# A change to a kernel

A Trainium2 kernel in raw Bass. Each change is traced through the code before it is run; then its result is given, and at the end why.

## The inputs

The reference program's inputs, by name, type and shape:

~~~text
r_dense_features: float32 [512, 128]
ids: int32 [512, 26]
tbl_0: float32 [1000, 128]
tbl_1: float32 [12500, 128]
tbl_2: float32 [1250, 128]
tbl_3: float32 [1000, 128]
tbl_4: float32 [1000, 128]
tbl_5: float32 [1000, 128]
tbl_6: float32 [125000, 128]
tbl_7: float32 [1000, 128]
tbl_8: float32 [1250, 128]
tbl_9: float32 [12500, 128]
tbl_10: float32 [1250, 128]
tbl_11: float32 [1000, 128]
tbl_12: float32 [12500, 128]
tbl_13: float32 [12500, 128]
tbl_14: float32 [12500, 128]
tbl_15: float32 [1000, 128]
tbl_16: float32 [12500, 128]
tbl_17: float32 [1000, 128]
tbl_18: float32 [1000, 128]
tbl_19: float32 [1000, 128]
tbl_20: float32 [12500, 128]
tbl_21: float32 [1000, 128]
tbl_22: float32 [1250, 128]
tbl_23: float32 [1250, 128]
tbl_24: float32 [1250, 128]
tbl_25: float32 [1250, 128]
W_top1: float32 [607, 512]
b_top1: float32 [512]
W_top2: float32 [512, 256]
b_top2: float32 [256]
W_top3: float32 [256, 1]
~~~

## The kernel

This version passes the check below.

~~~python
import itertools
from contextlib import ExitStack
import concourse.bass as bass
from concourse import mybir
BATCH = 512
FEATURES = 26
DIM = 128
TILE = 128
TILES = BATCH // TILE
HIDDEN1 = 512
HIDDEN2 = 256
SLOT_PITCH = 32
ONEHOT_TABLES = [0, 3, 4, 5, 7, 11, 15, 17, 18, 19, 21]
ONEHOT_ROWS = 1000
ROW_CHUNKS = 8
ROW_PARTS = ONEHOT_ROWS // ROW_CHUNKS
ROW_PIECES = [(0, 112), (112, ROW_PARTS)]
TABLE_BUFFERS = 3
ID_ROWS = 32
IDS_AHEAD = 2
SLOTS = FEATURES + 1
GATHERED_TABLES = [f for f in range(FEATURES) if f not in ONEHOT_TABLES]
N_ONEHOT = len(ONEHOT_TABLES)
N_GATHERED = len(GATHERED_TABLES)
DENSE_SLOT = N_ONEHOT
FIRST_GATHERED_SLOT = N_ONEHOT + 1
SLOT_FEATURE = ONEHOT_TABLES + [FEATURES] + GATHERED_TABLES
PAIR_CHUNKS = 5
FULL_COPIES = [(0, 0, 0, 1), (1, 0, 17, 1), (2, 0, 5, 1), (3, 0, 22, 1)]
PAIR_COPIES = [(q, c, a, step, PAIR_CHUNKS, SLOTS) for q, c, a, step in FULL_COPIES]
PAIR_COPIES += [(2, 0, 11, 1, 5, 18), (3, 0, 7, 1, 4, 10), (1, 2, 4, 2, 2, 7), (0, 4, 16, 1, 1, 13)]
def dlrm_tower(nc, gather_ids, onehot_ids, spread, tables, dense_t, w_pairs, w_dense, small, w2, identity,
               out):
    F32, I32 = mybir.dt.float32, mybir.dt.int32
    F16, F32R = mybir.dt.float16, mybir.dt.float32r
    ALU, ACT = mybir.AluOpType, mybir.ActivationFunctionType
    BATCH_T = 4
    BATCHES = -(-N_GATHERED // BATCH_T)
    BATCH_SIZE = [min(BATCH_T, N_GATHERED - BATCH_T * b) for b in range(BATCHES)]
    GROUP = 4
    GROUPS = TILE // GROUP
    WARMING = 30
    CHUNKS1 = HIDDEN1 // 128
    CHUNKS2 = HIDDEN2 // 128
    BANK_BLOCKS = CHUNKS1 - 1
    ctx = ExitStack()
    with ctx:
        def sb(name, shape, dt=F32):
            return ctx.enter_context(nc.sbuf_tensor(name, shape, dt))
        def pb(name, shape):
            return ctx.enter_context(nc.psum_tensor(name, shape, F32))
        def sem(name):
            return ctx.enter_context(nc.semaphore(name))
        gather_idx = sb("gather_idx", [128, TILES, N_GATHERED], I32)
        rows = sb("rows", [128, 2, N_GATHERED, DIM])
        embT = sb("embT", [128, BATCH, SLOT_PITCH])
        pairs = sb("pairs", [128, 2, PAIR_CHUNKS, TILE])
        ident = sb("ident", [128, 128])
        ids_i = sb("ids_i", [ID_ROWS, BATCH], I32)
        ids_f = sb("ids_f", [128, BATCH], F16)
        spread_f = sb("spread_f", [128, N_ONEHOT, ROW_PARTS], F16)
        ids_h = sb("ids_h", [ROW_PARTS, N_ONEHOT, BATCH], F16)
        warmed = sb("warmed", [128, 128], F16)
        zeros = sb("zeros", [128, 128], F16)
        table = sb("table", [ROW_PARTS, TABLE_BUFFERS, ROW_CHUNKS, DIM])
        high = sb("high", [ROW_PARTS, 2, ROW_CHUNKS, DIM], F32R)
        low = sb("low", [ROW_PARTS, 2, ROW_CHUNKS, DIM], F32R)
        onehot = sb("onehot", [ROW_PARTS, 2, ROW_CHUNKS, BATCH], F32R)
        denseT = sb("denseT", [128, BATCH])
        wp = sb("wp", [128, PAIR_CHUNKS, HIDDEN1])
        wd = sb("wd", [128, 2, HIDDEN1])
        w2s = sb("w2s", [128, CHUNKS1, HIDDEN2])
        smalls = sb("smalls", [128, CHUNKS1 + 2 * CHUNKS2])
        b1s, b2s = smalls[:, 0:CHUNKS1], smalls[:, CHUNKS1:CHUNKS1 + CHUNKS2]
        w3s = smalls[:, CHUNKS1 + CHUNKS2:CHUNKS1 + 2 * CHUNKS2]
        h1 = sb("h1", [128, 2, CHUNKS1, TILE])
        h2 = sb("h2", [128, 2, CHUNKS2, TILE])
        y = sb("y", [1, BATCH])
        turned = [pb(f"turned{i}", [128, BATCH_T, TILE]) for i in range(2)]
        dots = pb("dots", [128, GROUPS, SLOT_PITCH])
        mlp = [[pb(f"mlp{s}_{i}", [128, 512]) for i in range(2)] for s in range(2)]
        half = BATCH // SLOT_PITCH
        HALF_BATCH = BATCH // 2
        relative = [mlp[1][i] for i in range(2)]
        selected = [dots[:, half * i:half * (i + 1), :].rearrange("p a b -> p (a b)") for i in range(2)]
        gather_ids_loaded = sem("gather_ids_loaded")
        ident_loaded = sem("ident_loaded")
        spread_loaded = sem("spread_loaded")
        onehot_ids_loaded = sem("onehot_ids_loaded")
        first_loaded = [sem(f"first_loaded{i}") for i in range(2)]
        table_loaded = [sem(f"table_loaded{i}") for i in range(TABLE_BUFFERS)]
        mlp_loaded = sem("mlp_loaded")
        dense_loaded = sem("dense_loaded")
        gathered = [[sem(f"gathered{i}_{b}") for b in range(BATCHES)] for i in range(2)]
        zeros_ready = sem("zeros_ready")
        ids_padded = sem("ids_padded")
        spread_padded = sem("spread_padded")
        ids_converted = sem("ids_converted")
        ids_spread = sem("ids_spread")
        ids_relative = sem("ids_relative")
        high_ready = sem("high_ready")
        low_ready = sem("low_ready")
        onehot_ready = sem("onehot_ready")
        table_selected = sem("table_selected")
        table_placed = sem("table_placed")
        dense_placed = sem("dense_placed")
        weights_added = sem("weights_added")
        transposed = sem("transposed")
        batch_placed = [sem("batch_placed_act"), sem("batch_placed_dve")]
        pairs_zeroed = sem("pairs_zeroed")
        dots_done = sem("dots_done")
        pairs_copied = [sem("pairs_copied_act"), sem("pairs_copied_dve")]
        layer1_done = sem("layer1_done")
        h1_ready = [sem("h1_ready_act"), sem("h1_ready_dve")]
        layer2_done = sem("layer2_done")
        h2_ready = [sem("h2_ready_act"), sem("h2_ready_dve")]
        layer3_done = sem("layer3_done")
        y_ready = sem("y_ready")
        stored = sem("stored")
        HALF = ROW_CHUNKS // 2
        def parts(i):
            return [(0, HALF), (HALF, ROW_CHUNKS)] if i == 0 else [(0, ROW_CHUNKS)]
        def highs_to(i, chunk):
            return sum(len(parts(n)) for n in range(i)) + sum(first <= chunk for first, _ in parts(i))
        def lows_to(i, chunk):
            return 2 * i + 1 + chunk // HALF
        def loads_of(i):
            return i // TABLE_BUFFERS + (i % TABLE_BUFFERS > 0)
        NAMES = {"T": "table", "D": "dots", "B": "batch", "P": "dense", "L": "layer1", "M": "layer2", "Y": "layer3",
                 "X": "mixed"}
        STEPS = [(NAMES[w[0]], *map(int, w[1:].split("."))) for w in """
            T0 T1 B0.0 T2 B0.1 T3 T4 B0.2 T5 B0.3 T6 B1.0 T7 T8 B1.1 T9
            T10.0 B1.2 T10.1 T10.2 D0.0 T10.3 D0.1 T10.4 D0.2 P0 B1.3 B2.0 P1
            X0.0 B2.1 X0.1 B2.2 X0.2 X0.3 B2.3 M0
            X1.0 Y0 B3.0 X1.1 B3.1 X1.2 X1.3 P2 B3.2 M1 B3.3
            X2.0 Y1 X2.1 X2.2 X2.3 P3 M2
            L3 Y2 M3 Y3""".split()]
        def batch_no(t, b):
            return t * BATCHES + b
        def batch_placer(n):
            return 0 if n < 2 * BATCHES else n % 2
        def placed_by(engine, n):
            return sum(batch_placer(b) == engine for b in range(n))
        MLP_LOADS = [(smalls[:, :], small), (wd[:, :, :], w_dense), (w2s[:, :, :], w2)]
        MLP_LOADS += [(wp[:, c:last, :], w_pairs[:, c:last, :]) for c, last in ((0, 3), (3, PAIR_CHUNKS))]
        MLP_LOADED = 16 * len(MLP_LOADS)
        block = ctx.enter_context(nc.Block())
        @block.sync
        def _(sp):
            def load_rows(i, first, last, done):
                rows_of_part = tables[ONEHOT_TABLES[i]][:, :].rearrange("(p c) d -> p c d", c=ROW_CHUNKS)
                for a, b in ROW_PIECES:
                    sp.dma_start(table[a:b, i % TABLE_BUFFERS, first:last, :], rows_of_part[a:b, first:last, :]
                                 ).then_inc(done, 16)
            def load_table(i):
                if i >= TABLE_BUFFERS:
                    sp.wait_ge(low_ready, lows_to(i - TABLE_BUFFERS, ROW_CHUNKS - 1))
                load_rows(i, 0, ROW_CHUNKS, table_loaded[i % TABLE_BUFFERS])
            def load_weights(n):
                dst, src = MLP_LOADS[n]
                sp.dma_start(dst, src).then_inc(mlp_loaded, 16)
            sp.dma_start(gather_idx[:, :, :], gather_ids).then_inc(gather_ids_loaded, 16)
            for n, (first, last) in enumerate(parts(0)):
                load_rows(0, first, last, first_loaded[n])
            load_table(1)
            load_table(2)
            sp.dma_start(ident[:, :], identity).then_inc(ident_loaded, 16)
            load_table(3)
            load_table(4)
            sp.dma_start(denseT[:, :], dense_t).then_inc(dense_loaded, 16)
            load_table(5)
            for n in range(len(MLP_LOADS)):
                load_table(6 + n)
                load_weights(n)
            sp.wait_ge(y_ready, TILES)
            sp.dma_start(out, y[0:1, :]).then_inc(stored, 16)
            sp.wait_ge(stored, 16)
        @block.gpsimd
        def _(pool):
            for first, last in ((ID_ROWS, 64), (64, 128)):
                nc.gpsimd.memset(spread_f[first:last, :, :], 0.0).then_inc(spread_padded, 1)
            pool.wait_ge(gather_ids_loaded, 16)
            for t in range(TILES):
                for n in range(N_GATHERED):
                    b = n // BATCH_T
                    if t >= 2 and n % BATCH_T == 0:
                        pool.wait_ge(transposed, batch_no(t - 2, b) + 1)
                    pool.indirect_dma_start(
                        out=rows[:, t % 2, n, :], out_offset=None, in_=tables[GATHERED_TABLES[n]][:, :],
                        in_offset=bass.IndirectOffsetOnAxis(ap=gather_idx[:, t, n:n + 1], axis=0),
                    ).then_inc(gathered[t % 2][b], 16)
        def hidden(t, m):
            return mlp[t % 2][m // BANK_BLOCKS][:, (m % BANK_BLOCKS) * TILE:(m % BANK_BLOCKS + 1) * TILE]
        def place_batch(eng, copy, engine, t, b):
            eng.wait_ge(transposed, batch_no(t, b) + 1)
            n, s = BATCH_SIZE[b], FIRST_GATHERED_SLOT + BATCH_T * b
            bank = turned[batch_no(t, b) % 2]
            copy(embT[:, t * TILE:(t + 1) * TILE, s:s + n].rearrange("p b s -> p s b"),
                 bank[:, 0:n, :]).then_inc(batch_placed[engine], 1)
        COPIES = [[(j, copy) for j in groups for copy in PAIR_COPIES[0:4]] +
                  [(j, copy) for copy in PAIR_COPIES[4:] for j in groups] for groups in ((0, 1), (2, 3))]
        ALL = 2 * len(PAIR_COPIES)
        def copy_dots(eng, copy, engine, t, first, after):
            if first == 0:
                eng.wait_ge(dots_done, t + 1)
                if t == 0:
                    eng.wait_ge(pairs_zeroed, 1)
                if t >= 2:
                    eng.wait_ge(layer1_done, 2 * (t - 1))
            for n in range(first, after):
                j, (q, c, column, step, columns, height) = COPIES[engine][n]
                source = dots[32 * j:32 * j + height, :, column:column + step * (columns - 1) + 1:step]
                under = [k for k in range(n) if COPIES[engine][k][0] == j and COPIES[engine][k][1][0] == q]
                if under:
                    eng.wait_ge(pairs_copied[engine], ALL * t + under[-1] + 1)
                copy(pairs[32 * q:32 * q + height, t % 2, c:c + columns, GROUPS * j:GROUPS * (j + 1)],
                     source.rearrange("p g c -> p c g")).then_inc(pairs_copied[engine], 1)
        @block.scalar
        def _(act):
            def copy(dst, src):
                return nc.scalar.copy(dst, src)
            def relate_ids(i):
                act.wait_ge(ids_spread, i + 1)
                nc.scalar.copy(ids_h[:, i, :], relative[i % 2][0:ROW_PARTS, :]).then_inc(ids_relative, 1)
            def split_high(i):
                for n, (first, last) in enumerate(parts(i)):
                    if i == 0:
                        act.wait_ge(first_loaded[n], 16 * len(ROW_PIECES))
                    else:
                        act.wait_ge(table_loaded[i % TABLE_BUFFERS], 16 * len(ROW_PIECES) * loads_of(i))
                    if i >= 2:
                        act.wait_ge(table_selected, i - 1)
                    nc.scalar.copy(high[:, i % 2, first:last, :], table[:, i % TABLE_BUFFERS, first:last, :]
                                   ).then_inc(high_ready, 1)
            def step(kind, t, i=0):
                if kind == "table" and t < N_ONEHOT - 1:
                    if t + IDS_AHEAD < N_ONEHOT:
                        relate_ids(t + IDS_AHEAD)
                    if t + 2 < N_ONEHOT:
                        split_high(t + 2)
                    act.wait_ge(table_selected, t + 1)
                    nc.scalar.copy(embT[:, :, t], selected[t % 2]).then_inc(table_placed, 1)
                elif kind == "table" and i == 0:
                    act.wait_ge(table_selected, t + 1)
                    nc.scalar.copy(embT[:, 0:HALF_BATCH, t], selected[t % 2][:, 0:HALF_BATCH]).then_inc(table_placed, 1)
                elif kind == "table" and i == 4:
                    act.wait_ge(table_selected, t + 2)
                    nc.scalar.copy(embT[:, HALF_BATCH:BATCH, t], mlp[1][1][:, 0:HALF_BATCH]).then_inc(table_placed, 1)
                elif kind == "batch" and batch_placer(batch_no(t, i)) == 0:
                    place_batch(act, copy, 0, t, i)
                elif kind == "dots" and i == 2:
                    copy_dots(act, copy, 0, t, 0, ALL)
                elif kind == "layer1" or kind == "mixed" and i == CHUNKS1 - 1:
                    if kind == "mixed":
                        copy_dots(act, copy, 0, t + 1, 0, 2)
                    act.wait_ge(layer1_done, 2 * t + 1)
                    for m in range(BANK_BLOCKS):
                        last = nc.scalar.activation(h1[:, t % 2, m, :], hidden(t, m), ACT.Relu, bias=b1s[:, m:m + 1])
                    last.then_inc(h1_ready[0], 1)
                    if kind == "mixed":
                        copy_dots(act, copy, 0, t + 1, 2, ALL)
                elif kind == "layer2":
                    act.wait_ge(layer2_done, CHUNKS2 * t + 1)
                    nc.scalar.activation(h2[:, t % 2, 0, :], mlp[t % 2][0][:, 0:TILE], ACT.Relu,
                                         bias=b2s[:, 0:1]).then_inc(h2_ready[0], 1)
            act.dma_start(ids_i[:, :], onehot_ids).then_inc(onehot_ids_loaded, 16)
            act.dma_start(spread_f[0:ID_ROWS, :, :], spread).then_inc(spread_loaded, 16)
            act.wait_ge(zeros_ready, 1)
            nc.scalar.activation(warmed[:, :], zeros[:, :], ACT.Identity)
            act.wait_ge(onehot_ids_loaded, 16)
            nc.scalar.copy(ids_f[0:ID_ROWS, :], ids_i[:, :]).then_inc(ids_converted, 1)
            relate_ids(0)
            split_high(0)
            relate_ids(1)
            split_high(1)
            for s in STEPS:
                step(*s)
        @block.vector
        def _(dve):
            def copy(dst, src):
                return nc.vector.tensor_copy(dst, src)
            def make_onehot(i, first, last):
                if i >= 2:
                    dve.wait_ge(table_selected, i - 1)
                dve.wait_ge(ids_relative, i + 1)
                for c in range(first, last):
                    nc.vector.tensor_scalar(onehot[:, i % 2, c, :], ids_h[:, i, :], float(c),
                                            None, ALU.is_equal).then_inc(onehot_ready, 1)
            def split_low(i, n):
                first, last = HALF * n, HALF * (n + 1)
                dve.wait_ge(high_ready, highs_to(i, first))
                if i >= 2:
                    dve.wait_ge(table_selected, i - 1)
                nc.vector.tensor_tensor(low[:, i % 2, first:last, :], table[:, i % TABLE_BUFFERS, first:last, :],
                                        high[:, i % 2, first:last, :].bitcast(F32), ALU.subtract
                                        ).then_inc(low_ready, 1)
            def step(kind, t, i=0):
                if kind == "table":
                    if t + 1 < N_ONEHOT:
                        make_onehot(t + 1, 0, 2)
                        split_low(t + 1, 0)
                        make_onehot(t + 1, 2, HALF + 1)
                        split_low(t + 1, 1)
                        make_onehot(t + 1, HALF + 1, ROW_CHUNKS)
                    if t == 2:
                        dve.wait_ge(dense_loaded, 16)
                        nc.vector.tensor_copy(embT[:, :, DENSE_SLOT], denseT[:, :]).then_inc(dense_placed, 1)
                    if t + 1 == N_ONEHOT and i == 0:
                        dve.wait_ge(mlp_loaded, MLP_LOADED)
                        nc.vector.tensor_tensor(wd[:, 0, :], wd[:, 0, :], wd[:, 1, :], ALU.add
                                                ).then_inc(weights_added, 1)
                elif kind == "batch" and batch_placer(batch_no(t, i)) == 1:
                    place_batch(dve, copy, 1, t, i)
                elif kind == "dots" and i == 2:
                    copy_dots(dve, copy, 1, t, 0, ALL)
                elif kind == "layer1" or kind == "mixed" and i == CHUNKS1 - 1:
                    if kind == "mixed":
                        copy_dots(dve, copy, 1, t + 1, 0, 6)
                    dve.wait_ge(layer1_done, 2 * (t + 1))
                    for m in range(BANK_BLOCKS, CHUNKS1):
                        last = nc.vector.tensor_scalar(h1[:, t % 2, m, :], hidden(t, m), b1s[:, m:m + 1], 0.0,
                                                       ALU.add, ALU.max)
                    last.then_inc(h1_ready[1], 1)
                    if kind == "mixed":
                        copy_dots(dve, copy, 1, t + 1, 6, ALL)
                elif kind == "layer2":
                    dve.wait_ge(layer2_done, CHUNKS2 * (t + 1))
                    nc.vector.tensor_scalar(h2[:, t % 2, 1, :], mlp[t % 2][1][:, 0:TILE], b2s[:, 1:2], 0.0,
                                            ALU.add, ALU.max).then_inc(h2_ready[1], 1)
                elif kind == "layer3":
                    dve.wait_ge(layer3_done, t + 1)
                    nc.vector.tensor_copy(y[0:1, t * TILE:(t + 1) * TILE], mlp[t % 2][0][0:1, 3 * TILE:4 * TILE]
                                          ).then_inc(y_ready, 1)
            nc.vector.memset(zeros[:, :], 0.0).then_inc(zeros_ready, 1)
            for first, last in ((ID_ROWS, 64), (64, 128)):
                nc.vector.memset(ids_f[first:last, :], 0.0).then_inc(ids_padded, 1)
            nc.vector.memset(pairs[:, :, :, :], 0.0).then_inc(pairs_zeroed, 1)
            for n in range(2):
                make_onehot(0, HALF * n, HALF * (n + 1))
                split_low(0, n)
            for s in STEPS:
                step(*s)
        @block.tensor
        def _(pe):
            def cols(m):
                return slice(128 * m, 128 * (m + 1))
            def spread_ids(i):
                if i == 0:
                    pe.wait_ge(ids_padded, 2)
                    pe.wait_ge(spread_padded, 2)
                    pe.wait_ge(spread_loaded, 16)
                    pe.wait_ge(ids_converted, 1)
                if i >= 2:
                    pe.wait_ge(ids_relative, i - 1)
                nc.tensor.matmul(relative[i % 2][0:ROW_PARTS, :], spread_f[:, i, :], ids_f[:, :], start=True, stop=True
                                 ).then_inc(ids_spread, 1)
            def wait_dots(t):
                for engine in range(2):
                    pe.wait_ge(batch_placed[engine], placed_by(engine, batch_no(t + 1, 0)))
                if t == 0:
                    pe.wait_ge(table_placed, N_ONEHOT)
                    pe.wait_ge(dense_placed, 1)
                if t >= 1:
                    for engine in range(2):
                        pe.wait_ge(pairs_copied[engine], ALL * t)
            def dots_of(t, first, after):
                for g in range(first, after):
                    for j in range(GROUP):
                        s = t * TILE + GROUPS * j + g
                        last = nc.tensor.matmul(dots[32 * j:32 * j + SLOTS, g, 0:SLOTS],
                                                embT[:, s, 0:SLOTS], embT[:, s, 0:SLOTS],
                                                start=True, stop=True)
                if after == GROUPS:
                    last.then_inc(dots_done, 1)
            def layer1_block(t, m, first, after):
                for c in range(first, after):
                    last = nc.tensor.matmul(hidden(t, m), wp[:, c, cols(m)], pairs[:, t % 2, c, :],
                                            start=False, stop=(c == PAIR_CHUNKS - 1), skip_group_check=True)
                if after == PAIR_CHUNKS and m >= BANK_BLOCKS - 1:
                    last.then_inc(layer1_done, 1)
            def step(kind, t, i=0):
                if kind == "table" and i == 0:
                    if t + IDS_AHEAD < N_ONEHOT:
                        spread_ids(t + IDS_AHEAD)
                    if t >= 2:
                        pe.wait_ge(table_placed, t - 1)
                    samples = slice(0, BATCH if t < N_ONEHOT - 1 else HALF_BATCH)
                    for first, after in ((0, HALF), (HALF, ROW_CHUNKS)):
                        order = [(part, c) for c in range(first, after) for part in (high, low)]
                        if t == 0:
                            order = [(part, c) for part in (high, low) for c in range(first, after)]
                        for part, c in order:
                            if c == first and part is high:
                                pe.wait_ge(high_ready, highs_to(t, c))
                            if c == first and part is low:
                                pe.wait_ge(low_ready, lows_to(t, c))
                            if part is high:
                                pe.wait_ge(onehot_ready, t * ROW_CHUNKS + c + 1)
                            last = nc.tensor.matmul(selected[t % 2][:, samples], part[:, t % 2, c, :],
                                                    onehot[:, t % 2, c, samples],
                                                    start=(part is high and c == 0),
                                                    stop=(part is low and c == ROW_CHUNKS - 1))
                    last.then_inc(table_selected, 1)
                elif kind == "table":
                    if i == 1:
                        pe.wait_ge(ids_relative, t)
                    for c in (2 * i - 2, 2 * i - 1):
                        for part in (high, low):
                            last = nc.tensor.matmul(mlp[1][1][:, 0:HALF_BATCH], part[:, t % 2, c, :],
                                                    onehot[:, t % 2, c, HALF_BATCH:BATCH],
                                                    start=(part is high and c == 0),
                                                    stop=(part is low and c == ROW_CHUNKS - 1))
                    if i == 4:
                        last.then_inc(table_selected, 1)
                elif kind == "batch":
                    n = batch_no(t, i)
                    if n == 0:
                        pe.wait_ge(ident_loaded, 16)
                    pe.wait_ge(gathered[t % 2][i], 16 * BATCH_SIZE[i] * (t // 2 + 1))
                    if n >= 2:
                        placer = batch_placer(n - 2)
                        pe.wait_ge(batch_placed[placer], placed_by(placer, n - 1))
                    for m in range(BATCH_SIZE[i]):
                        last = nc.tensor.transpose(turned[n % 2][:, m, :], rows[:, t % 2, BATCH_T * i + m, :],
                                                   ident[:, :])
                    last.then_inc(transposed, 1)
                elif kind == "dots":
                    if i == 0:
                        wait_dots(t)
                    dots_of(t, GROUPS * i // 3, GROUPS * (i + 1) // 3)
                elif kind == "dense":
                    if t == 0:
                        pe.wait_ge(mlp_loaded, MLP_LOADED)
                        pe.wait_ge(weights_added, 1)
                    if t == 1:
                        pe.wait_ge(table_placed, N_ONEHOT + 1)
                    if t >= 2:
                        pe.wait_ge(y_ready, t - 1)
                    for m in range(CHUNKS1):
                        nc.tensor.matmul(hidden(t, m), wd[:, 0, cols(m)], denseT[:, t * TILE:(t + 1) * TILE],
                                         start=(m % BANK_BLOCKS == 0), stop=False, skip_group_check=True)
                elif kind == "layer1":
                    for engine in range(2):
                        pe.wait_ge(pairs_copied[engine], ALL * (t + 1))
                    for m in range(CHUNKS1):
                        layer1_block(t, m, 0, PAIR_CHUNKS)
                elif kind == "mixed":
                    if i == 0:
                        for engine in range(2):
                            pe.wait_ge(pairs_copied[engine], ALL * (t + 1))
                        wait_dots(t + 1)
                    layer1_block(t, i, 0, PAIR_CHUNKS // 2)
                    if i < CHUNKS1 - 1:
                        dots_of(t + 1, GROUPS * i // (CHUNKS1 - 1), GROUPS * (i + 1) // (CHUNKS1 - 1))
                    layer1_block(t, i, PAIR_CHUNKS // 2, PAIR_CHUNKS)
                elif kind == "layer2":
                    pe.wait_ge(h1_ready[0], t + 1)
                    for m in range(CHUNKS2):
                        for c in range(CHUNKS1):
                            if m == 0 and c == BANK_BLOCKS:
                                pe.wait_ge(h1_ready[1], t + 1)
                            last = nc.tensor.matmul(mlp[t % 2][m][:, 0:TILE], w2s[:, c, 128 * m:128 * (m + 1)],
                                                    h1[:, t % 2, c, :], start=(c == 0), stop=(c == CHUNKS1 - 1))
                        last.then_inc(layer2_done, 1)
                elif kind == "layer3":
                    for c in range(CHUNKS2):
                        pe.wait_ge(h2_ready[c], t + 1)
                        last = nc.tensor.matmul(mlp[t % 2][0][0:1, 3 * TILE:4 * TILE], w3s[:, c:c + 1],
                                                h2[:, t % 2, c, :], start=(c == 0), stop=(c == CHUNKS2 - 1))
                    last.then_inc(layer3_done, 1)
            pe.wait_ge(zeros_ready, 1)
            for _ in range(WARMING):
                nc.tensor.matmul(mlp[0][0][:, 0:128], zeros[:, :], zeros[:, :], start=True, stop=True)
            for i in range(IDS_AHEAD):
                spread_ids(i)
            for s in STEPS:
                step(*s)
def pair_row(a, b):
    a, b = min(a, b), max(a, b)
    if b == FEATURES:
        return DIM + a
    return DIM + FEATURES + a * (2 * FEATURES - a - 1) // 2 + b - a - 1
def kernel(**inputs):
    import numpy as np
    import concourse.bacc as bacc
    from concourse.bass_utils import run_bass_kernel_spmd
    ids = np.asarray(inputs["ids"])
    w1 = np.asarray(inputs["W_top1"])
    column = np.zeros((128, PAIR_CHUNKS), int)
    for q, c, a, step, columns, height in PAIR_COPIES:
        column[32 * q:32 * q + height, c:c + columns] = np.arange(a, a + step * columns, step)
    place, placed = np.full((128, PAIR_CHUNKS), w1.shape[0]), set()
    for p, c in itertools.product(range(128), range(PAIR_CHUNKS)):
        pair = frozenset((p % 32, int(column[p, c])))
        if p % 32 < SLOTS and len(pair) == 2 and pair not in placed:
            placed.add(pair)
            place[p, c] = pair_row(*(SLOT_FEATURE[k] for k in pair))
    assert len(placed) == SLOTS * (SLOTS - 1) // 2
    padded = np.concatenate([w1, np.zeros((1, HIDDEN1), w1.dtype)])
    spread = np.zeros((ID_ROWS, N_ONEHOT, ROW_PARTS), np.float16)
    for i in range(N_ONEHOT):
        spread[i, i, :] = 1.0
    spread[N_ONEHOT] = np.arange(0, -ONEHOT_ROWS, -ROW_CHUNKS)
    onehot_ids = np.zeros((ID_ROWS, BATCH), ids.dtype)
    onehot_ids[0:N_ONEHOT] = ids[:, ONEHOT_TABLES].T
    onehot_ids[N_ONEHOT] = 1
    arrays = {
        "gather_ids": ids[:, GATHERED_TABLES].reshape(TILES, TILE, N_GATHERED).transpose(1, 0, 2),
        "onehot_ids": onehot_ids,
        "spread": spread,
        "dense_t": np.asarray(inputs["r_dense_features"]).T,
        "w_pairs": padded[place],
        "w_dense": np.stack([w1[0:DIM], w1[w1.shape[0] - DIM:]], axis=1),
        "small": np.concatenate([np.asarray(inputs[n]).reshape(-1, 128).T for n in ("b_top1", "b_top2", "W_top3")],
                                axis=1),
        "w2": np.asarray(inputs["W_top2"]).reshape(-1, 128, HIDDEN2).transpose(1, 0, 2),
        "identity": np.eye(128, dtype=np.float32),
    }
    arrays |= {f"tbl_{f}": np.asarray(inputs[f"tbl_{f}"]) for f in range(FEATURES)}
    arrays = {n: np.ascontiguousarray(a) for n, a in arrays.items()}
    nc = bacc.Bacc("TRN2", target_bir_lowering=False, num_devices=1)
    aps = {n: nc.dram_tensor(n, a.shape, mybir.dt.from_np(a.dtype), kind="ExternalInput").ap()
           for n, a in arrays.items()}
    out = nc.dram_tensor("out", (1, BATCH), mybir.dt.float32, kind="ExternalOutput").ap()
    dlrm_tower(nc, aps["gather_ids"], aps["onehot_ids"], aps["spread"],
               [aps[f"tbl_{f}"] for f in range(FEATURES)], aps["dense_t"], aps["w_pairs"], aps["w_dense"],
               aps["small"], aps["w2"], aps["identity"], out)
    r = run_bass_kernel_spmd(nc, [arrays], core_ids=[0])
    return r.results[0]["out"].reshape(BATCH, 1)
~~~

## The check

Each version is built for the chip and then run in the instruction-level simulator with its race detector on. The run must end, and the outputs must be finite and agree with the reference within bounds. A version can fail by a data race, a semaphore race, a deadlock, NaN or inf, wrong values, a read of memory that it has not written, or a refusal by the build. The simulator fills memory that was never written with NaN and refuses most reads of bytes that still belong to an earlier tile. The race detector takes semaphore waits and drains, with what follows from them, as order. Queue order serves between TensorE's matmuls and transposes, except in the row-tile case below; on another engine it does not order a compute instruction's write after an earlier compute instruction's read, whatever the distance. It also counts as data races, when nothing orders them, two engines on one PSUM bank and 32-partition quadrant, reads included; two matmuls from different row tiles of one tiling mode into one bank and quadrant; and two Pool instructions in which different Q7 cores both read or both write the same 16 partitions, the cores being counted from each operand's start partition. A wait on an engine's compute instruction covers its earlier compute instructions. Most reads of SBUF or PSUM bytes last written under another tensor's name are refused, padding included.

## Change 1, to the kernel above

~~~diff
--- before.py
+++ after.py
@@ -52,6 +52,7 @@
         def sem(name):
             return ctx.enter_context(nc.semaphore(name))
         gather_idx = sb("gather_idx", [128, TILES, N_GATHERED], I32)
+        pace = sb("pace", [128, 192])
         rows = sb("rows", [128, 2, N_GATHERED, DIM])
         embT = sb("embT", [128, BATCH, SLOT_PITCH])
         pairs = sb("pairs", [128, 2, PAIR_CHUNKS, TILE])
@@ -92,6 +93,7 @@
         mlp_loaded = sem("mlp_loaded")
         dense_loaded = sem("dense_loaded")
         gathered = [[sem(f"gathered{i}_{b}") for b in range(BATCHES)] for i in range(2)]
+        paced = sem("paced")
         zeros_ready = sem("zeros_ready")
         ids_padded = sem("ids_padded")
         spread_padded = sem("spread_padded")
@@ -180,6 +182,8 @@
             for first, last in ((ID_ROWS, 64), (64, 128)):
                 nc.gpsimd.memset(spread_f[first:last, :, :], 0.0).then_inc(spread_padded, 1)
             pool.wait_ge(gather_ids_loaded, 16)
+            pool.wait_ge(spread_padded, 2)
+            n_paced = 0
             for t in range(TILES):
                 for n in range(N_GATHERED):
                     b = n // BATCH_T
@@ -189,6 +193,10 @@
                         out=rows[:, t % 2, n, :], out_offset=None, in_=tables[GATHERED_TABLES[n]][:, :],
                         in_offset=bass.IndirectOffsetOnAxis(ap=gather_idx[:, t, n:n + 1], axis=0),
                     ).then_inc(gathered[t % 2][b], 16)
+                    if n_paced:
+                        pool.wait_ge(paced, n_paced)
+                    nc.gpsimd.memset(pace[:, :], 0.0).then_inc(paced, 1)
+                    n_paced += 1
         def hidden(t, m):
             return mlp[t % 2][m // BANK_BLOCKS][:, (m % BANK_BLOCKS) * TILE:(m % BANK_BLOCKS + 1) * TILE]
         def place_batch(eng, copy, engine, t, b):
~~~

### Trace

1. The hunks in order.
   - Hunk 1 adds the SBUF tensor `pace`, [128, 192] F32, between `gather_idx` and `rows`.
   - Hunk 2 adds one semaphore, `paced`.
   - Hunk 3 adds, on the Pool queue, `pool.wait_ge(spread_padded, 2)` and the Python counter `n_paced = 0`.
   - Hunk 4 adds, after each gather, a wait on `paced` when `n_paced` is not zero, a memset of `pace` that increments `paced`, and a counter step.

2. Space. `pace` takes 192 × 4 = 768 bytes per partition. The larger tensors are `embT` 65536, `onehot` 32768, `rows` 15360, `table` 12288, `ids_h` 11264, `wp` 10240, and `high` and `low` 8192 each, which makes 163840. The rest (`gather_idx` 240, `pairs` 5120, `ident` 512, `ids_i` 2048, `ids_f` 1024, `spread_f` 2750, `warmed` and `zeros` 512, `denseT` 2048, `wd` and `w2s` 8192, `smalls` 32, `h1` 4096, `h2` and `y` 4096) adds 30670. The total is 194510 before and 195278 after. The Trainium skill's SBUF page gives about 208 KiB usable, 212992 bytes, so about 17 KiB remain. Moving the later tensors by 768 bytes, a multiple of 32, keeps their element alignment.

3. Semaphore count. The list holds about fifty names with the arrays expanded, and one more stays far below 256. No other line uses `paced`.

4. Does the new wait on `spread_padded` block? The two spread memsets `nc.gpsimd.memset(spread_f[first:last, :, :], 0.0).then_inc(spread_padded, 1)` stand earlier on the same queue and wait on nothing. They bring the value to 2. The PE's own `pe.wait_ge(spread_padded, 2)` only reads it, and nothing clears it. Both increments are needed for 2, so no different increment can meet the wait.

5. The first memset of `pace`. At t = 0, n = 0 `n_paced` is 0, so no `paced` wait precedes it. Could its Q7 cores clash with those of the earlier memsets? It starts at partition 0 and covers 128 partitions, while the spread memsets start at 32 and 64. With cores counted from the start partition, different cores write partitions 32–127. The Trainium skill's GPSIMD page says successive Pool instructions are no barrier between the cores, and by the check's rule on different Q7 cores that both write the same 16 partitions these pairs need an order, such as a completion wait. The added `pool.wait_ge(spread_padded, 2)` supplies it for both memsets, and their bytes are also in another tensor.

6. Successive memsets of `pace`.
   - Trip 2 (t = 0, n = 1) waits for `paced` 1, which the first memset gives, then memsets and brings it to 2.
   - A middle trip, t = 2, n = 0, has had 30 memsets before it. It waits for 30 and then writes.
   - The last trip, t = 3, n = 14, waits for 59 and ends at 60.

   Each overwrite of the same bytes is therefore ordered after the one before. Each wait needs every increment issued so far, all by one engine, so the wait is unambiguous.

7. Can a `paced` wait hang? Every value it names comes from memsets already issued ahead of it, and a memset does not wait for the gather DMA to complete. The only outside waits of the Pool queue are `gather_ids_loaded` and `transposed`, both unchanged. At t = 2 the first is `transposed` ≥ 1, from B0.0. Batch B0.0 waits for `gathered[0][0]` at 16 × 4 = 64, given by four gathers that do not need a later Pool instruction. B1.x needs gathers of t = 1, which have no `transposed` wait. B2.0 needs `transposed` ≥ 1, already met in the PE order, and B3.0 needs `transposed` ≥ 5, from B1.0. No cycle appears.

8. Do gathers and memsets touch the same bytes? Gathers write `rows` and read `gather_idx`, while the memsets write `pace` only. `gather_idx` is still complete through `pool.wait_ge(gather_ids_loaded, 16)`. The reuse of `rows` is still held by `pool.wait_ge(transposed, batch_no(t - 2, b) + 1)` at each batch's first gather, ahead of that gather. The gather increments are unchanged: 16 per gather, 64 per full batch, 48 for the last batch of three.

9. Operand legality. A GpSimd memset of F32 in SBUF from partition 0 is among the engine's common operations, and PSUM is not touched. Nothing reads `pace`, so no unwritten byte is exposed. Vector instructions on the shared ports can delay the memsets, which costs time only: PE consumers wait on `gathered`, not on an assumed pace.

10. Weighing. The riskiest new accesses are the repeated full-width memsets of one buffer. Among themselves they are closed by `pool.wait_ge(paced, n_paced)`, and against the spread memsets by `pool.wait_ge(spread_padded, 2)`. Data values are unchanged. The forecast is a pass with later gathers.

Verdict before the run: it passes the check (chance of passing: 95 in 100).

### Result

The version passed the check. It also gave the right result on a Trainium2 chip.

## Why change 1 passed

A near version failed with a data race:

~~~text
RaceCondition: Serialization hazard (Pool instruction with Q7 core 0 writing SBUF partitions 32-47 then Pool instruction with Q7 core 2 writing SBUF partitions 32-47): the earlier instruction is Pool instruction #5 and engine Pool is only synchronized with Pool instructions through #4 when the current instruction issues; two Q7 cores both reading, or both writing, the same 16 SBUF partitions at the same time can corrupt data and hang the Pool engine (seen on trn2 hardware). Make the Pool engine wait for the earlier instruction's completion before it issues the current one.
Earlier instruction:
[cut]
~~~

From that version to this one:

~~~diff
--- before.py
+++ after.py
@@ -94,4 +94,5 @@
         dense_loaded = sem("dense_loaded")
         gathered = [[sem(f"gathered{i}_{b}") for b in range(BATCHES)] for i in range(2)]
+        paced = sem("paced")
         zeros_ready = sem("zeros_ready")
         ids_padded = sem("ids_padded")
@@ -182,4 +183,6 @@
                 nc.gpsimd.memset(spread_f[first:last, :, :], 0.0).then_inc(spread_padded, 1)
             pool.wait_ge(gather_ids_loaded, 16)
+            pool.wait_ge(spread_padded, 2)
+            n_paced = 0
             for t in range(TILES):
                 for n in range(N_GATHERED):
@@ -191,5 +194,8 @@
                         in_offset=bass.IndirectOffsetOnAxis(ap=gather_idx[:, t, n:n + 1], axis=0),
                     ).then_inc(gathered[t % 2][b], 16)
-                    nc.gpsimd.memset(pace[:, :], 0.0)
+                    if n_paced:
+                        pool.wait_ge(paced, n_paced)
+                    nc.gpsimd.memset(pace[:, :], 0.0).then_inc(paced, 1)
+                    n_paced += 1
         def hidden(t, m):
             return mlp[t % 2][m // BANK_BLOCKS][:, (m % BANK_BLOCKS) * TILE:(m % BANK_BLOCKS + 1) * TILE]
~~~

The weak point is the first `nc.gpsimd.memset(pace[:, :], 0.0)`. It starts at partition 0, so core 2 writes partitions 32–47. The earlier memset of `spread_f[first:last, :, :]` with `first` = 32 starts there, so core 0 writes the same 16 partitions. The memset from 64 conflicts likewise, with its core 0 against core 4 on 64–79.

The rule is in the message and the check: the earlier Pool instruction must complete before another core writes those partitions. The Trainium skill's GPSIMD page adds that consecutive Pool instructions are no barrier between Q7 cores. Different tensors do not help, because the hazard concerns partitions.

`pool.wait_ge(spread_padded, 2)` closes both pairs. The two `spread_f` memsets are the only increments, one each, so 2 means both are complete.

The near version lacks that line. `pool.wait_ge(gather_ids_loaded, 16)` follows a DMA and says nothing of the memsets. Its message names core 0, then core 2, on partitions 32–47, with Pool synchronized only through #4 and the earlier instruction #5. The instructions are cut, but only the `spread_f` memset from 32 has core 0 writing those partitions, and only a `pace` memset has core 2 writing there.

The `paced` chain orders later `pace` memsets, which put the same core on each partition. Whether the wait alone would pass was not run.

The trace in hindsight. The forecast was right. Step 5 decided it: it compared start partitions 0, 32 and 64, found different cores on partitions 32–127 and closed the pair with the `spread_padded` wait. The near version's message shows that pair's hazard on 32–47.

The recount agrees: 163840 + 30670 = 194510 bytes before and 195278 after; 60 memsets, the last waiting for 59; gather increments of 64 and 48 per batch; `transposed` thresholds 1 and 5.

The result settles step 7's doubt about a hang and step 9's about legality. It does not show that the chain of step 6 is needed by itself.

To carry over. When a Pool memset is added after Pool memsets with other start partitions, count the Q7 cores from each start. Where different cores write the same 16 partitions, look for a wait on the earlier memset's completion, even if the tensors differ.
